# Residual layer norm spread over Vector, Scalar and GpSimd, and a later node-feature load in the first convolution

A Trainium2 kernel in raw Bass, reviewed for correctness before it was run.

## The reference

~~~python
import numpy as np
import jax
import jax.numpy as jnp
def _softmax(x, axis=-1):
    return jax.nn.softmax(x, axis=axis)
def _gelu(x):
    return jax.nn.gelu(x, approximate=True)
def _silu(x):
    return jax.nn.silu(x)
def _sigmoid(x):
    return jax.nn.sigmoid(x)
def _layernorm(x, axis=-1, eps=1e-05):
    m = jnp.mean(x, axis=axis, keepdims=True)
    v = jnp.var(x, axis=axis, keepdims=True)
    return (x - m) / jnp.sqrt(v + eps)
def _scatter_add(tgt, idx, src, axis=0):
    return tgt.at[idx].add(src)
def _segment_sum(src, seg, n):
    return jax.ops.segment_sum(src, seg, n)
kernel_name = 'mk_gnn_resnorm_d2_gnn_r8_24be26'
def setup_inputs(seed: int=0):
    np.random.seed(seed)
    _w = jnp.asarray
    def _rec_inputs():
        import jax
        import jax.numpy as jnp
        _gk = jax.random.key(seed)
        x = -0.000202 + 1 * jax.random.normal(jax.random.fold_in(_gk, 1), (12500, 64), jnp.float32)
        _s = jax.random.randint(jax.random.fold_in(_gk, 2), (100000,), 0, 12500, jnp.int32)
        _d = jax.random.randint(jax.random.fold_in(_gk, 3), (100000,), 0, 12500, jnp.int32)
        _loop = jnp.arange(12500, dtype=jnp.int32)
        src = jnp.concatenate([_s, _d, _loop])
        dst = jnp.concatenate([_d, _s, _loop])
        _o = jnp.argsort(dst, stable=True)
        src = src[_o]
        dst = dst[_o]
        edge_attr_16 = -5.3897e-05 + 0.999841 * jax.random.normal(jax.random.fold_in(_gk, 11), (212500, 16), jnp.float32)
        return (x, src, dst, edge_attr_16)
    x, src, dst, edge_attr_16 = _rec_inputs()
    def _L0_gnn_setup():
        import jax, jax.numpy as jnp
        import numpy as np
        N, E, D, ED, H, O = (12500, 200000, 64, 16, 64, 64)
        key = jax.random.key(seed)
        ks = jax.random.split(key, 8)
        fan_in = 2 * D + ED
        s = 1.0 / np.sqrt(fan_in)
        return {'x': jax.random.normal(ks[0], (N, D), dtype=jnp.float32), 'edge_attr': jax.random.normal(ks[1], (E, ED), dtype=jnp.float32), 'edge_index': jax.random.randint(ks[2], (2, E), 0, N, dtype=jnp.int32), 'W1': jax.random.normal(ks[3], (fan_in, H), dtype=jnp.float32) * s, 'b1': jnp.zeros((H,), dtype=jnp.float32), 'W2': jax.random.normal(ks[4], (2 * H + ED, H), dtype=jnp.float32) * s, 'b2': jnp.zeros((H,), dtype=jnp.float32), 'W3': jax.random.normal(ks[5], (2 * H + ED, O), dtype=jnp.float32) * s, 'b3': jnp.zeros((O,), dtype=jnp.float32)}
    _L0_gnn_all = _L0_gnn_setup()
    _L0_gnn_in = {k: v for k, v in _L0_gnn_all.items() if k in ('W1', 'b1', 'W2', 'b2', 'W3', 'b3')}
    del _L0_gnn_all
    def _L1_gnn_setup():
        import jax, jax.numpy as jnp
        import numpy as np
        N, E, F, FE, L = (6250, 100000, 64, 16, 2)
        AVG_DEG_LOG = float(np.log(17.0))
        EPS_STD = 1e-05
        EPS_BN = 1e-05
        def _pna_layer(x, src, dst, edge_attr, We, be, Wp, bp, Wo, bo, Wl, bl, g, b):
            n = x.shape[0]
            e = edge_attr @ We.T + be
            m = jnp.concatenate([x[dst], x[src], e], axis=-1) @ Wp.T + bp
            ones = jnp.ones((m.shape[0],), x.dtype)
            cnt = jax.ops.segment_sum(ones, dst, n)
            ssum = jax.ops.segment_sum(m, dst, n)
            denom = jnp.maximum(cnt, 1.0)[:, None]
            mean = ssum / denom
            mean_sq = jax.ops.segment_sum(m * m, dst, n) / denom
            std = jnp.sqrt(jnp.maximum(mean_sq - mean * mean, 0.0) + EPS_STD)
            mn = jax.ops.segment_min(m, dst, n)
            mn = jnp.where(jnp.isfinite(mn), mn, 0.0)
            mx = jax.ops.segment_max(m, dst, n)
            mx = jnp.where(jnp.isfinite(mx), mx, 0.0)
            agg = jnp.concatenate([mean, mn, mx, std, ssum], axis=-1)
            deg = jnp.maximum(cnt, 1.0)[:, None]
            amp = jnp.log(deg + 1.0) / AVG_DEG_LOG
            att = AVG_DEG_LOG / jnp.log(deg + 1.0)
            out = jnp.concatenate([agg, agg * amp, agg * att], axis=-1)
            out = jnp.concatenate([x, out], axis=-1) @ Wo.T + bo
            out = out @ Wl.T + bl
            mu = out.mean(axis=0)
            var = out.var(axis=0)
            out = (out - mu) / jnp.sqrt(var + EPS_BN) * g + b
            return jax.nn.relu(out)
        key = jax.random.key(seed)
        ks = jax.random.split(key, 13)
        s = 0.05
        return {'x': jax.random.normal(ks[0], (N, F), jnp.float32), 'edge_index': jax.random.randint(ks[1], (2, E), 0, N, dtype=jnp.int32), 'edge_attr': jax.random.normal(ks[2], (E, FE), jnp.float32), 'W_edge': s * jax.random.normal(ks[3], (L, F, FE), jnp.float32), 'b_edge': s * jax.random.normal(ks[4], (L, F), jnp.float32), 'W_pre': s * jax.random.normal(ks[5], (L, F, 3 * F), jnp.float32), 'b_pre': s * jax.random.normal(ks[6], (L, F), jnp.float32), 'W_post': s * jax.random.normal(ks[7], (L, F, 16 * F), jnp.float32), 'b_post': s * jax.random.normal(ks[8], (L, F), jnp.float32), 'W_lin': s * jax.random.normal(ks[9], (L, F, F), jnp.float32), 'b_lin': s * jax.random.normal(ks[10], (L, F), jnp.float32), 'bn_gamma': jnp.ones((L, F), jnp.float32), 'bn_beta': jnp.zeros((L, F), jnp.float32)}
    _L1_gnn_all = _L1_gnn_setup()
    _L1_gnn_in = {k: v for k, v in _L1_gnn_all.items() if k in ('W_edge', 'b_edge', 'W_pre', 'b_pre', 'W_post', 'b_post', 'W_lin', 'b_lin', 'bn_gamma', 'bn_beta')}
    del _L1_gnn_all
    return {'x': x, 'src': src, 'dst': dst, 'edge_attr_16': edge_attr_16, 'L0_gnn_W1': _L0_gnn_in['W1'], 'L0_gnn_b1': _L0_gnn_in['b1'], 'L0_gnn_W2': _L0_gnn_in['W2'], 'L0_gnn_b2': _L0_gnn_in['b2'], 'L0_gnn_W3': _L0_gnn_in['W3'], 'L0_gnn_b3': _L0_gnn_in['b3'], 'L1_gnn_W_edge': _L1_gnn_in['W_edge'], 'L1_gnn_b_edge': _L1_gnn_in['b_edge'], 'L1_gnn_W_pre': _L1_gnn_in['W_pre'], 'L1_gnn_b_pre': _L1_gnn_in['b_pre'], 'L1_gnn_W_post': _L1_gnn_in['W_post'], 'L1_gnn_b_post': _L1_gnn_in['b_post'], 'L1_gnn_W_lin': _L1_gnn_in['W_lin'], 'L1_gnn_b_lin': _L1_gnn_in['b_lin'], 'L1_gnn_bn_gamma': _L1_gnn_in['bn_gamma'], 'L1_gnn_bn_beta': _L1_gnn_in['bn_beta']}
def reference(x, src, dst, edge_attr_16, L0_gnn_W1, L0_gnn_b1, L0_gnn_W2, L0_gnn_b2, L0_gnn_W3, L0_gnn_b3, L1_gnn_W_edge, L1_gnn_b_edge, L1_gnn_W_pre, L1_gnn_b_pre, L1_gnn_W_post, L1_gnn_b_post, L1_gnn_W_lin, L1_gnn_b_lin, L1_gnn_bn_gamma, L1_gnn_bn_beta):
    import jax
    import jax.numpy as jnp
    def _L0_gnn_ref(x, edge_attr, edge_index, W1, b1, W2, b2, W3, b3):
        import jax, jax.numpy as jnp
        import numpy as np
        N, E, D, ED, H, O = (12500, 200000, 64, 16, 64, 64)
        src = edge_index[0]
        dst = edge_index[1]
        n_nodes = x.shape[0]
        def conv(h, W, b):
            m = jnp.concatenate([h[dst], h[src], edge_attr], axis=1) @ W + b
            return jax.ops.segment_sum(m, dst, num_segments=n_nodes)
        h = jax.nn.relu(conv(x, W1, b1))
        h = jax.nn.relu(conv(h, W2, b2))
        return conv(h, W3, b3)
    def _L1_gnn_ref(x, edge_index, edge_attr, W_edge, b_edge, W_pre, b_pre, W_post, b_post, W_lin, b_lin, bn_gamma, bn_beta):
        import jax, jax.numpy as jnp
        import numpy as np
        N, E, F, FE, L = (6250, 100000, 64, 16, 2)
        AVG_DEG_LOG = float(np.log(17.0))
        EPS_STD = 1e-05
        EPS_BN = 1e-05
        def _pna_layer(x, src, dst, edge_attr, We, be, Wp, bp, Wo, bo, Wl, bl, g, b):
            n = x.shape[0]
            e = edge_attr @ We.T + be
            m = jnp.concatenate([x[dst], x[src], e], axis=-1) @ Wp.T + bp
            ones = jnp.ones((m.shape[0],), x.dtype)
            cnt = jax.ops.segment_sum(ones, dst, n)
            ssum = jax.ops.segment_sum(m, dst, n)
            denom = jnp.maximum(cnt, 1.0)[:, None]
            mean = ssum / denom
            mean_sq = jax.ops.segment_sum(m * m, dst, n) / denom
            std = jnp.sqrt(jnp.maximum(mean_sq - mean * mean, 0.0) + EPS_STD)
            mn = jax.ops.segment_min(m, dst, n)
            mn = jnp.where(jnp.isfinite(mn), mn, 0.0)
            mx = jax.ops.segment_max(m, dst, n)
            mx = jnp.where(jnp.isfinite(mx), mx, 0.0)
            agg = jnp.concatenate([mean, mn, mx, std, ssum], axis=-1)
            deg = jnp.maximum(cnt, 1.0)[:, None]
            amp = jnp.log(deg + 1.0) / AVG_DEG_LOG
            att = AVG_DEG_LOG / jnp.log(deg + 1.0)
            out = jnp.concatenate([agg, agg * amp, agg * att], axis=-1)
            out = jnp.concatenate([x, out], axis=-1) @ Wo.T + bo
            out = out @ Wl.T + bl
            mu = out.mean(axis=0)
            var = out.var(axis=0)
            out = (out - mu) / jnp.sqrt(var + EPS_BN) * g + b
            return jax.nn.relu(out)
        src, dst = (edge_index[0], edge_index[1])
        for l in range(L):
            x = _pna_layer(x, src, dst, edge_attr, W_edge[l], b_edge[l], W_pre[l], b_pre[l], W_post[l], b_post[l], W_lin[l], b_lin[l], bn_gamma[l], bn_beta[l])
        return x
    edge_index = jnp.stack([src, dst])
    x = _layernorm(x + _L0_gnn_ref(x, edge_attr_16, edge_index, L0_gnn_W1, L0_gnn_b1, L0_gnn_W2, L0_gnn_b2, L0_gnn_W3, L0_gnn_b3), axis=-1)
    x = _layernorm(x + _L1_gnn_ref(x, edge_index, edge_attr_16, L1_gnn_W_edge, L1_gnn_b_edge, L1_gnn_W_pre, L1_gnn_b_pre, L1_gnn_W_post, L1_gnn_b_post, L1_gnn_W_lin, L1_gnn_b_lin, L1_gnn_bn_gamma, L1_gnn_bn_beta), axis=-1)
    return x
_drawn_inputs = setup_inputs
def setup_inputs(seed=0):
    import zlib
    import numpy as np
    out = dict(_drawn_inputs(seed))
    spreads = {'L0_gnn_b1': (0.0, 0.1),
     'L0_gnn_b2': (0.0, 0.537),
     'L0_gnn_b3': (0.0, 0.8),
     'L1_gnn_bn_gamma': (1.0, 0.2),
     'L1_gnn_bn_beta': (0.0, 0.1)}
    factors = {'L1_gnn_b_edge': 4.025, 'L1_gnn_b_post': 8.0, 'L1_gnn_b_lin': 8.0}
    for name, (base, spread) in spreads.items():
        noise = np.random.default_rng([zlib.crc32(name.encode()), seed]).standard_normal(out[name].shape)
        drawn = base * np.exp(spread * noise) if base else spread * noise
        out[name] = jnp.asarray(drawn.astype(out[name].dtype))
    for name, factor in factors.items():
        out[name] = (out[name] * factor).astype(out[name].dtype)
    return out
~~~

## The kernel before

This version passed the check below.

Parts that the change does not touch are left out, as marked.

~~~python
from contextlib import ExitStack
import numpy as np
import concourse.bass as bass
from concourse import mybir
F32 = mybir.dt.float32
I32 = mybir.dt.int32
I16 = mybir.dt.int16
BF16 = mybir.dt.bfloat16
ALU = mybir.AluOpType
ACT = mybir.ActivationFunctionType
AX_X = mybir.AxisListType.X
N, E, D, FE = 12500, 212500, 64, 16
P = 128
G = 8
H = 2
J = G // H
GE = G * P
SLOTS = 4
NG = -(-E // (GE * SLOTS)) * SLOTS
EP = NG * GE
CH = 512
NCH = -(-N // CH)
NP = NCH * CH
assert N + P <= NP
B = CH // P
BLOCKS = -(-N // P)
TURNS = NG // SLOTS
KC = D + FE + 1
RESET = -float(2.0 ** 127)
EPS_LN = 1e-5
EPS_STD = 1e-5
EPS_BN = 1e-5
AVG_LOG = float(np.log(17.0))
LAYERS = 2
def gate(eng):
    eng.nop(nofuse=True)
class Chip:
# ... lines 38 to 40 left out
    def scope(self, ctx):
# ... lines 42 to 44 left out
        sb = lambda name, shape, dt=F32: ctx.enter_context(nc.sbuf_tensor(name + tag, shape, dt))
        ps = lambda name, shape, dt=F32: ctx.enter_context(nc.psum_tensor(name + tag, shape, dt))
        sems = []
        def sem(name):
            sems.append(nc.alloc_semaphore(name + tag))
# ... lines 50 to 65 left out
class WeightSteps:
# ... lines 67 to 114 left out
    def scalar(self, nc, act):
# ... lines 116 to 135 left out
        nc.scalar.activation(w.post_bias[:, :], p_e[0:D, 2 * D:2 * D + 1], ACT.Identity,
                             bias=self.bl_c[:, 0:1]).then_inc(self.s_done, 1)
    def vector(self, v):
        v.memset(self.be_c[D:, :], 1.0).then_inc(self.s_one, 1)
        v.memset(self.w.post[D:, 2, D:], 0.0).then_inc(self.s_one, 1)
def prepare(chip, dst_pad, flags, ws, weights):
    nc = chip.nc
    halves = [(t, min(P, NG - t * P)) for t in range(-(-NG // P))]
    with ExitStack() as ctx:
# ... lines 145 to 191 left out
        @block.gpsimd
        def _(pool):
            pool.memset(chip.ident[:, :], 0.0).then_inc(s_zero, 1)
            pool.iota(chip.ramp[:, :], [[1, P]], base=0, channel_multiplier=0,
                      allow_small_or_imprecise_dtypes=True)
            pool.iota(chip.shifts[:, :], [[-P, NP // P]], base=0, channel_multiplier=0,
                      allow_small_or_imprecise_dtypes=True)
            pool.wait_ge(s_zero, 1)
            pool.affine_select(out=chip.ident[:, :], in_=chip.ident[:, :], compare_op=ALU.not_equal,
                               fill=1.0, base=0, pattern=[[-1, P]], channel_multiplier=1).then_inc(s_ident, 1)
            for step in steps[1:]:
                step.load(pool)
        @block.vector
        def _(v):
            done = [0]
            def then(ins, wait=True):
                done[0] += 1
                ins.then_inc(s_v, 1)
# ... lines 210 to 215 left out
            for t, n in halves:
                then(v.tensor_copy(first[0:n, t:t + 1], cur[0:n, t, 0:1]), wait=t == 1)
            for t, n in halves:
                v.tensor_scalar(rel[0:n, t, :], cur[0:n, t, :], first[0:n, t:t + 1], None, ALU.subtract)\
                 .then_inc(s_table, 1)
            v.wait_ge(s_nxt, 32)
            for t, n in halves:
                then(v.tensor_tensor(change[0:n, t, :], cur[0:n, t, :], nxt[0:n, t, :], ALU.not_equal))
                v.wait_ge(s_table, t + 2)
                then(v.scalar_tensor_tensor(out=mark[0:n, t, :], in0=rel[0:n, t, :], scalar=1.0,
                                            in1=change[0:n, t, :], op0=ALU.add, op1=ALU.mult))
                v.tensor_scalar(last[0:n, t, :], mark[0:n, t, :], -1.0, None, ALU.add).then_inc(s_table, 1)
            v.wait_ge(s_prev, 32)
            for t, n in halves:
# ... lines 230 to 235 left out
            v.memset(chip.blocks[:, 2 + ends.shape[-1]:], BLOCKS)
            then(v.tensor_tensor(span[:, 0, :], rows[:, 1, :], rows[:, 0, :], ALU.subtract))
            then(v.tensor_scalar(span[:, 1, :], span[:, 0, :], 7, None, ALU.arith_shift_right))
            v.memset(wf[:, 0, 0:1], 1.0)
            v.memset(wf[:, 5, 0:1], 0.0)
            v.tensor_copy(wf[:, 5, 1:], span[:, 1, :])
            v.tensor_scalar(wf[:, 0, 1:], span[:, 1, :], 1.0, None, ALU.add)
            v.memset(chip.regs[:, 2, 0:1], N)
            v.tensor_copy(chip.regs[:, 2, 1:], rows[:, 0, :])
            then(v.memset(wf[:, 1, :], 1.0))
            v.tensor_copy(chip.regs[:, 0, :], wf[:, 0, :])
            then(v.tensor_tensor_scan(wf[:, 2, :], wf[:, 1, :], wf[:, 5, :], 0.0, ALU.mult, ALU.add))
            then(v.tensor_tensor(wf[:, 3, :], wf[:, 2, :], wf[:, 5, :], ALU.subtract))
            v.tensor_copy(chip.regs[:, 1, :], wf[:, 3, :])
        turns = [(tile, t, n) for tile in (rel, last) for t, n in halves]
# ... lines 251 to 280 left out
def build_hot(chip, v, hot, table, entry, beyond=None):
    for j in range(G):
# ... lines 283 to 285 left out
        else:
            ins = v.tensor_scalar(hot[:, j, :], chip.ramp[:, :], column, chip.shifts[:, bass.ds(beyond, 1)],
                                  ALU.subtract, ALU.is_equal)
    return ins
def load_entry(chip, eng, row, entry, low, high):
# ... lines 291 to 305 left out
class DegreeSteps:
# ... lines 307 to 314 left out
    def scalar(self, nc, act):
# ... lines 316 to 319 left out
        act.wait_ge(self.s_max, 2)
        nc.scalar.activation(d[:, 6, :], d[:, 5, :], ACT.Ln, bias=self.one[:, 0:1]).then_inc(self.s_log, 1)
        act.wait_ge(self.s_rows, 4)
        for n in range(1, 5):
            act.dma_start(self.view(n), d[:, n, :]).then_inc(self.s_out, 16)
        act.wait_ge(self.s_out, 64)
    def vector(self, v):
# ... lines 327 to 331 left out
        v.wait_ge(self.s_max, 2)
        v.reciprocal(d[:, 1, :], d[:, 5, :]).then_inc(self.s_rows, 1)
        v.wait_ge(self.s_log, 1)
        v.reciprocal(d[:, 7, :], d[:, 6, :]).then_inc(self.s_max, 1)
        v.tensor_scalar(d[:, 4, :], d[:, 6, :], 1.0 / AVG_LOG, None, ALU.mult).then_inc(self.s_rows, 1)
        v.wait_ge(self.s_max, 3)
        v.tensor_scalar(d[:, 3, :], d[:, 7, :], AVG_LOG, None, ALU.mult).then_inc(self.s_rows, 1)
def conv_pass(chip, table, src_pad, ea_pad, W, bias, out_rows, relu, first=False,
              degree_rows=None):
    nc = chip.nc
    acc = chip.acc
    M = KC if first else D
    with ExitStack() as ctx:
# ... lines 345 to 378 left out
        s_part = sem("s_part")
        s_added = sem("s_added")
        s_hot_x = sem("s_hot_x")
        s_part_x = sem("s_part_x")
        s_added_x = sem("s_added_x")
        block = ctx.enter_context(nc.Block())
        degrees = DegreeSteps(sb, sem, acc, degree_rows) if degree_rows is not None else None
        h_row = lambda c: chip.h[:, bass.ds(c, 1), :].rearrange("p a f -> p (a f)")
        @block.sync
        def _(sp):
            def store(c):
                sp.wait_ge(s_h, c + 2)
                gate(sp)
                sp.dma_start(out_rows[bass.ds(c * P, P), :], h_row(c)).then_inc(s_out, 16)
            with sp.Fori(0, NG // SLOTS) as k:
                for r in range(SLOTS):
                    g = k * SLOTS + r
                    sp.wait_ge(s_hot, g + 1)
                    sp.dma_start(idx[:, r, :].rearrange("p (h j) -> p h j", h=H),
                                 edge_views(src_pad, g)).then_inc(s_idx[r], 16)
                    if first:
                        for h in range(H):
                            sp.dma_start(data[:, r, J * h:J * h + J, D:D + FE],
                                         ea_pad[bass.ds(g * GE + h * J * P, J * P), :]
                                         .rearrange("(p j) f -> p j f", p=P)).then_inc(s_ea[r], 16)
                if out_rows is not None:
                    finished_blocks(chip, sp, k - 1, store)
            if out_rows is not None:
                finished_blocks(chip, sp, TURNS - 1, store)
                sp.wait_ge(s_out, 16 * BLOCKS)
        @block.gpsimd
        def _(pool):
            with pool.Fori(0, NG // SLOTS) as k:
                for r in range(SLOTS):
                    pool.wait_ge(s_idx[r], k * 16 + 16)
                    gate(pool)
                    for j in range(G):
                        pool.indirect_dma_start(
                            out=data[:, r, j, 0:D], out_offset=None, in_=table[:, :],
                            in_offset=bass.IndirectOffsetOnAxis(ap=idx[:, r, j:j + 1], axis=0),
                        ).then_inc(s_row[r], 16)
        @block.scalar
        def _(act):
            act.dma_start(wa[:, :], W[0:D, :]).then_inc(s_w, 16)
            act.dma_start(wsum[0:D + FE, 0:D], W[D:, :]).then_inc(s_w, 16)
            act.dma_start(wsum[KC - 1:KC, 0:D], bias.rearrange("(a f) -> a f", a=1)).then_inc(s_w, 16)
            nc.scalar.copy(wsum[:, D:], chip.ident[0:KC, KC - 1:KC]).then_inc(s_pick, 1)
            if first:
                act.dma_start(chip.h[:, :, :], table.rearrange("(c p) f -> p c f", p=P))\
                   .then_inc(s_x, 16)
                act.wait_ge(s_x, 16)
            if degrees:
                degrees.scalar(nc, act)
            def stage(c):
                act.wait_ge(s_h, c + 1)
                nc.scalar.copy(h_in[:, :], h_row(c))
                nc.scalar.copy(sums[:, :], acc[0:KC, bass.ds(c * P, P)]).then_inc(s_copy, 1)
                act.wait_ge(s_h_turn, c + 1)
                nc.scalar.copy(h_t[:, :], p_turn[:, 0:P]).then_inc(s_h_t, 1)
            with act.Fori(0, TURNS) as k:
                def summed():
                    e = (k + 1) * SLOTS
                    total = (load_entry(chip, act, 0, e, 1, NP // P)
                             + load_entry(chip, act, 1, e, 0, NG * NP // P))
                    act.wait_ge(s_added, e + SLOTS)
                    act.wait_ge(s_added_x, act.snap(total.with_bounds(min_val=1, max_val=NG * NP // P)))
                finished_blocks(chip, act, k, stage, summed)
        @block.tensor
        def _(pe):
            def products(out, r):
                for j in range(G):
                    mm = pe.matmul(out[0:M, 0:P], data[:, r, j, 0:M], hot[:, r % 2, j, :],
                                   start=(j == 0), stop=(j == G - 1))
                return mm
            def convolve(c):
                pe.wait_ge(s_copy, c + 1)
                gate(pe)
                pe.transpose(p_turn[:, 0:P], h_in[:, :], chip.ident[:, :]).then_inc(s_h_turn, 1)
                pe.matmul(p_sums[:, 0:D + 1], sums[:, :], wsum[:, :], start=True, stop=True).then_inc(s_sums, 1)
                pe.wait_ge(s_h_t, c + 1)
                gate(pe)
                pe.matmul(p_own[:, 0:D], h_t[:, :], wa[:, :], start=True, stop=True).then_inc(s_conv, 1)
            pe.wait_ge(s_w, 48)
            pe.wait_ge(s_pick, 1)
            pe.wait_ge(s_ready, 1)
            with pe.Fori(0, NG // SLOTS) as k:
                for r in range(SLOTS):
                    g = k * SLOTS + r
                    pe.wait_ge(s_row[r], k * 16 * G + 16 * G)
                    if first:
                        pe.wait_ge(s_ea[r], k * 16 * H + 16 * H)
                    pe.wait_ge(s_hot, g + 3)
                    pe.wait_ge(s_added, g + SLOTS - 1)
                    gate(pe)
                    products(part[:, r % 2], r).then_inc(s_part, 1)
# ... lines 474 to 481 left out
        def _(v):
            def add(base, n, sums):
                at = v.snap((base + n * P).with_bounds(min_val=0, max_val=NP - P))
                return v.tensor_tensor(acc[0:M, bass.ds(at, P)], acc[0:M, bass.ds(at, P)], sums[0:M, 0:P], ALU.add)
            def finish(k, r, g):
                base = load_entry(chip, v, 2, g + 1, 0, N)
                v.wait_ge(s_part, g + 1)
                v.wait_ge(s_added, g + SLOTS)
                add(base, 0, part[:, r % 2]).then_inc(s_added, 1)
                def more(n, x):
                    if_ready = g + SLOTS + 1
                    v.wait_ge(s_added, if_ready)
                    build_hot(chip, v, hot[:, r % 2], chip.dst, g + 1, n).then_inc(s_hot_x, 1)
                    v.wait_ge(s_part_x, x)
                    add(base, n, part_x).then_inc(s_added_x, 1)
                    v.wait_ge(s_added_x, x + 1)
                further_windows(chip, v, g + 1, more)
# ... lines 499 to 501 left out
            v.memset(data[:, :, :, KC - 1:KC], 1.0).then_inc(s_ready, 1)
            v.memset(acc[0:M, :], 0.0).then_inc(s_added, SLOTS)
            v.memset(scratch[:, 0:1], 0.0).then_inc(s_added_x, 1)
            v.memset(scratch[:, 2:3], 0.0).then_inc(s_h, 1)
# ... lines 506 to 508 left out
            def body(k, r, ahead):
                g = k * SLOTS + r
                finish(k, r, g)
                if ahead:
                    build_hot(chip, v, hot[:, r % 2], chip.dst, g + 3).then_inc(s_hot, 1)
            def rows(c):
# ... lines 515 to 520 left out
                ins = v.scalar_tensor_tensor(out=out, in0=p_own[:, 0:D], scalar=cnt, in1=part_s[:, 0:D],
                                             op0=ALU.mult, op1=ALU.add)
                if relu:
                    ins.then_inc(s_pre, 1)
# ... lines 525 to 527 left out
            with v.Fori(0, last_k) as k:
                for r in range(SLOTS):
                    body(k, r, True)
                finished_blocks(chip, v, k, rows)
            for r in range(SLOTS):
                body(last_k, r, r < SLOTS - 2)
            finished_blocks(chip, v, last_k, rows)
def pipeline(eng, *stages):
    deep = max(lag for lag, _ in stages)
    start = deep + 2
    pairs = (NCH - start) // 2
    def turn(t):
        for lag, body in stages:
            if 0 <= t - lag < NCH:
                body(t - lag, (t - lag) % 2, (t - lag) // 2)
    for t in range(start):
        turn(t)
    with eng.Fori(0, pairs) as k:
        for t in (start, start + 1):
            for lag, body in stages:
                c = t - lag
                body(k * 2 + c, c % 2, k + c // 2)
    for t in range(start + 2 * pairs, NCH + deep):
        turn(t)
def reused(eng, sem, c):
    if not isinstance(c, int):
        eng.wait_ge(sem, c - 1)
    elif c >= 2:
        eng.wait_ge(sem, c - 1)
def stored(eng, sem, c, n):
    if not isinstance(c, int) or c >= 2:
        eng.wait_ge(sem, n * 16)
def spread(row, c, parts):
    return row[bass.ds(c * CH, CH)].rearrange("(a n) -> a n", a=1).broadcast_to([parts, CH])
def final_count(i):
    return 16 * ((NCH + 1 - i) // 2)
def rows_of(t, c):
    return t[bass.ds(c * CH, CH), :].rearrange("(b p) f -> p b f", p=P)
def residual_norm(chip, a, b_rows, out_rows, w=None, q_rows=None):
    nc = chip.nc
    PIECES = 5
    W = NP // P // PIECES
    with ExitStack() as ctx:
        sb, ps, sem = chip.scope(ctx)
        b = sb("b", [P, PIECES * W, D])
        sq = sb("sq", [P, W, D])
        mean = sb("mean", [P, PIECES, W])
        var = sb("var", [P, PIECES, W])
        eps = sb("eps", [P, 1])
        x_in = sb("x_in", [P, 2, B, D])
        x_t = sb("x_t", [D, 2, CH])
        q_stage = sb("q_stage", [P, 2, B, D])
        p_x = ps("p_x", [D, 2, CH])
        p_q = ps("p_q", [P, 2, CH])
        s_in = sem("s_in")
        s_turn = sem("s_turn")
        s_xt = sem("s_xt")
        s_q = sem("s_q")
        s_stage = sem("s_stage")
        s_q_out = [sem(f"s_q_out{i}") for i in (0, 1)]
        s_a = [sem(f"s_a{n}") for n in range(PIECES)]
        s_v = sem("s_v")
        s_sd = sem("s_sd")
        s_var = sem("s_var")
        s_norm = sem("s_norm")
        s_out = sem("s_out")
        block = ctx.enter_context(nc.Block())
        view = lambda t, n: t[n * W * P:(n + 1) * W * P, :].rearrange("(c p) f -> p c f", p=P)
        piece = lambda t, n: t[:, n * W:(n + 1) * W, :]
        @block.sync
        def _(sp):
            for n in range(PIECES):
                sp.dma_start(piece(b, n), view(b_rows, n)).then_inc(s_a[n], 16)
            for n in range(PIECES):
                sp.wait_ge(s_norm, n + 1)
                sp.dma_start(view(out_rows, n), piece(b, n)).then_inc(s_out, 16)
            if w:
                def store(c, i, n):
                    sp.wait_ge(s_stage, c + 1)
                    gate(sp)
                    sp.dma_start(rows_of(q_rows, c), q_stage[:, i]).then_inc(s_q_out[i], 16)
                pipeline(sp, (0, store))
                for i in (0, 1):
                    sp.wait_ge(s_q_out[i], final_count(i))
            sp.wait_ge(s_out, 16 * PIECES)
        @block.gpsimd
        def _(pool):
            def load(c, i, n):
                reused(pool, s_turn, c)
                gate(pool)
                pool.tensor_copy(x_in[:, i], b[:, bass.ds(c * B, B), :]).then_inc(s_in, 1)
            if w:
                pool.wait_ge(s_norm, PIECES)
                pipeline(pool, (0, load))
        @block.tensor
        def _(pe):
            def turn(c, i, n):
                pe.wait_ge(s_in, c + 1)
                reused(pe, s_xt, c)
                gate(pe)
                for m in range(B):
                    t = pe.transpose(p_x[:, i, m * P:(m + 1) * P], x_in[:, i, m, :], chip.ident[:, :])
                t.then_inc(s_turn, 1)
            def multiply(c, i, n):
                pe.wait_ge(s_xt, c + 1)
                reused(pe, s_stage, c)
                gate(pe)
                for m in range(B):
                    t = pe.matmul(p_q[:, i, m * D:(m + 1) * D], x_t[:, i, m * P:(m + 1) * P],
                                  w.source[:, :], start=True, stop=True)
                t.then_inc(s_q, 1)
            if w:
                pipeline(pe, (0, turn), (1, multiply))
        @block.scalar
        def _(act):
            for n in range(PIECES):
                act.wait_ge(s_var, n + 1)
                nc.scalar.activation(var[:, n, :], var[:, n, :], ACT.Sqrt, bias=eps[:, 0:1],
                                     scale=1.0 / D).then_inc(s_sd, 1)
            def copy_x(c, i, n):
                act.wait_ge(s_turn, c + 1)
                reused(act, s_q, c)
                nc.scalar.copy(x_t[:, i, :], p_x[:, i, :]).then_inc(s_xt, 1)
            def to_rows(c, i, n):
                act.wait_ge(s_q, c + 1)
                stored(act, s_q_out[i], c, n)
                nc.scalar.copy(q_stage[:, i, :, :],
                               p_q[:, i, 0:B * D].rearrange("p (b f) -> p b f", b=B)).then_inc(s_stage, 1)
            if w:
                pipeline(act, (0, copy_x), (2, to_rows))
        @block.vector
        def _(v):
            steps = [0]
            def then(ins):
                steps[0] += 1
                ins.then_inc(s_v, 1)
                v.wait_ge(s_v, steps[0])
            then(v.memset(eps[:, :], EPS_LN))
            def finish(n):
                v.wait_ge(s_sd, n + 1)
                then(v.reciprocal(var[:, n, :], var[:, n, :]))
                r3 = var[:, n, :].unsqueeze(2).broadcast_to([P, W, D])
                v.tensor_tensor(piece(b, n), piece(a, n), r3, ALU.mult).then_inc(s_norm, 1)
            for n in range(PIECES):
                v.wait_ge(s_a[n], 16)
                x = piece(a, n)
                then(v.tensor_tensor(x, x, piece(b, n), ALU.add))
                then(v.tensor_reduce(mean[:, n, :], x, AX_X, ALU.add))
                then(v.tensor_scalar(mean[:, n, :], mean[:, n, :], 1.0 / D, None, ALU.mult))
                m3 = mean[:, n, :].unsqueeze(2).broadcast_to([P, W, D])
                then(v.tensor_tensor(x, x, m3, ALU.subtract))
                then(v.tensor_tensor(sq[:, :, :], x, x, ALU.mult))
                v.tensor_reduce(var[:, n, :], sq[:, :, :], AX_X, ALU.add).then_inc(s_var, 1)
                if n:
                    finish(n - 1)
            finish(PIECES - 1)
def pna_pass(chip, w, q_rows, src_pad, ea_t, flags):
    nc = chip.nc
    acc = chip.acc2
    with ExitStack() as ctx:
        sb, ps, sem = chip.scope(ctx)
        idx = sb("idx", [P, SLOTS, G], I32)
        data = sb("data", [P, SLOTS, G, D])
        feat = sb("feat", [FE, 2, GE])
        flag = sb("flag", [1, 2, GE], BF16)
        ones = sb("ones", [1, P], BF16)
        t3 = sb("t3", [P, SLOTS, G, 3, D])
        reset = sb("reset", [P, 2, GE], BF16)
        run = sb("run", [P, 2, GE])
        back = sb("back", [P, G, P])
        hot = sb("hot", [P, 2, 2, G, P])
        scratch = sb("scratch", [1, 8])
        p_feat = ps("p_feat", [P, CH])
        p_flag = ps("p_flag", [P, GE])
        p_turn = ps("p_turn", [P, GE])
        p_back = ps("p_back", [P, GE])
        part = ps("part", [P, 2, 2, P])
        s_idx = [sem(f"s_idx{r}") for r in range(SLOTS)]
        s_edge = [sem(f"s_edge{i}") for i in (0, 1)]
        s_row = [sem(f"s_row{r}") for r in range(SLOTS)]
        s_ready = sem("s_ready")
        s_feat = sem("s_feat")
        s_t = sem("s_t")
        s_flag = sem("s_flag")
        s_reset = sem("s_reset")
        s_split = sem("s_split")
        s_turn = sem("s_turn")
        s_run = sem("s_run")
        s_back = sem("s_back")
        s_bcopy = sem("s_bcopy")
        s_hot = sem("s_hot")
        s_part = sem("s_part")
        s_added = sem("s_added")
        s_hot_x = sem("s_hot_x")
        s_part_x = sem("s_part_x")
        s_added_x = sem("s_added_x")
        block = ctx.enter_context(nc.Block())
        last_k = NG // SLOTS - 1
        def turns(eng, body):
            with eng.Fori(0, last_k) as k:
                for r in range(SLOTS):
# ... lines 729 to 743 left out
        @block.gpsimd
        def _(pool):
            with pool.Fori(0, NG // SLOTS) as k:
                for r in range(SLOTS):
                    pool.wait_ge(s_idx[r], k * 16 + 16)
                    gate(pool)
                    for j in range(G):
                        pool.indirect_dma_start(
                            out=data[:, r, j, :], out_offset=None, in_=q_rows[:, :],
                            in_offset=bass.IndirectOffsetOnAxis(ap=idx[:, r, j:j + 1], axis=0),
                        ).then_inc(s_row[r], 16)
        @block.tensor
        def _(pe):
# ... lines 757 to 790 left out
            def sum_stage(e, slot, turn=None):
                par = slot % 2
                turn_back(e, par)
                pe.wait_ge(s_hot, e + 1)
                pe.wait_ge(s_added, e + 1)
                gate(pe)
                sums(0, slot, par)
# ... lines 798 to 828 left out
        def _(act):
# ... lines 830 to 833 left out
            def split(g, r):
                act.wait_ge(s_t, g + 1 + SLOTS)
                t = t3[:, r, :, 1, :]
                nc.scalar.mul(t3[:, r, :, 0, :], t, -1.0)
                nc.scalar.activation(t3[:, r, :, 2, :], t, ACT.Square).then_inc(s_split, 1)
            def copy_back(e):
                act.wait_ge(s_back, e + 1)
# ... lines 841 to 854 left out
        def _(v):
            def make_t(k, r):
# ... lines 857 to 859 left out
                v.tensor_tensor(t3[:, r, :, 1, :], data[:, r, :, :],
                                p_feat[:, :].rearrange("p (j f) -> p j f", j=G), ALU.add).then_inc(s_t, 1)
            def add(base, n, x):
                at = v.snap((base + n * P).with_bounds(min_val=0, max_val=NP - P))
                return v.tensor_tensor(acc[:, :, bass.ds(at, P)], acc[:, :, bass.ds(at, P)], part[:, x], ALU.add)
            def finish(e, par):
                base = load_entry(chip, v, 2, e, 0, N)
                v.wait_ge(s_part, e + 1)
                v.wait_ge(s_added, e + 1)
                add(base, 0, 0).then_inc(s_added, 1)
                def more(n, x):
                    v.wait_ge(s_added, e + 2)
                    build_hot(chip, v, hot[:, par, 0], chip.dst, e, n)
                    build_hot(chip, v, hot[:, par, 1], chip.last, e, n).then_inc(s_hot_x, 1)
                    v.wait_ge(s_part_x, x)
                    add(base, n, 1).then_inc(s_added_x, 1)
                    v.wait_ge(s_added_x, x + 1)
                further_windows(chip, v, e, more)
            def body(k, r, has_next):
# ... lines 879 to 886 left out
                v.tensor_tensor_scan(run[:, r % 2, :], reset[:, r % 2, :], p_turn[:, :],
                                     run[:, (r + 1) % 2, GE - 1:GE], ALU.add, ALU.max).then_inc(s_run, 1)
                finish(i, (r + 1) % 2)
            for n, (s, count) in enumerate(((s_t, SLOTS), (s_flag, 2), (s_reset, 1), (s_bcopy, 1), (s_added_x, 1))):
                v.memset(scratch[:, n:n + 1], 0.0).then_inc(s, count)
# ... lines 892 to 894 left out
            v.memset(run[:, 1, :], 0.0).then_inc(s_run, 1)
            v.memset(acc[:, :, :], 0.0).then_inc(s_added, 1)
            make_t(0, 0)
            turns(v, body)
            finish(NG, 1)
def pna_nodes(chip, w, x_rows, rows):
    nc = chip.nc
# ... lines 902 to 904 left out
    with ExitStack() as ctx:
# ... lines 906 to 913 left out
        mom = sb("mom", [P, 2, CH])
        var = sb("var", [P, 2, CH])
        stat_a = sb("stat_a", [P, 2, CH])
        stat_b = sb("stat_b", [P, 2, CH])
# ... lines 918 to 953 left out
        def _(pe):
# ... lines 955 to 966 left out
            def post(c, i, n):
                pe.wait_ge(s["stats"], c + 1)
                pe.wait_ge(s["sd"], c + 1)
                pe.wait_ge(s["xc"], c + 1)
                reused(pe, s["y"], c)
# ... lines 972 to 979 left out
        def _(act):
# ... lines 981 to 989 left out
            def squares(c, i, n):
                act.wait_ge(s["mom"], c + 1)
                reused(act, s["sd"], c)
                nc.scalar.activation(var[high, i, :], mom[low, i, :], ACT.Square).then_inc(s["sq"], 1)
            def copy_x(c, i, n):
                act.wait_ge(s["xt"], c + 1)
                reused(act, s["post"], c)
                nc.scalar.copy(stat_c[high, i, :], xt[0:D, i, :]).then_inc(s["xc"], 1)
            def deviation(c, i, n):
                act.wait_ge(s["var"], c + 1)
                reused(act, s["post"], c)
                nc.scalar.activation(stat_b[high, i, :], var[high, i, :], ACT.Sqrt,
                                     bias=eps[high, 0:1]).then_inc(s["sd"], 1)
            act.wait_ge(s["eps"], 1)
            pipeline(act, (3, copy_x), (2, node_part), (1, features), (3, deviation), (2, squares))
        @block.gpsimd
        def _(pool):
            def scale_node_part(c, i, n):
                pool.wait_ge(s["pn"], c + 1)
                pool.wait_ge(s_deg[i], n * 32 + 32)
                reused(pool, s["post"], c)
                pool.tensor_tensor(has[:, i, :], has[:, i, :], pn[:, i, :], ALU.mult).then_inc(s["hasp"], 1)
                pool.tensor_tensor(stat_c[low, i, :], cnt[:, i, :], pn[low, i, :], ALU.mult).then_inc(s["cp"], 1)
            pipeline(pool, (3, scale_node_part))
        @block.vector
        def _(v):
            span = lambda c: bass.ds(c * CH, CH)
            def moments(c, i, n):
                v.wait_ge(s_rden[i], n * 16 + 16)
                reused(v, s["stats"], c)
                reused(v, s["sq"], c)
                v.tensor_tensor(mom[:, i, :], acc[:, 0, span(c)], rden[:, i, :], ALU.mult).then_inc(s["mom"], 1)
            def variance(c, i, n):
                v.wait_ge(s["sq"], c + 1)
                v.scalar_tensor_tensor(out=var[high, i, :], in0=var[high, i, :], scalar=-1.0,
                                       in1=mom[high, i, :], op0=ALU.mult, op1=ALU.add).then_inc(s["dv"], 1)
                v.wait_ge(s["dv"], c + 1)
                v.tensor_scalar(var[high, i, :], var[high, i, :], 0.0, None, ALU.max).then_inc(s["var"], 1)
            def stats(c, i, n):
                v.wait_ge(s["hasp"], c + 1)
# ... lines 1030 to 1034 left out
                v.tensor_tensor(stat_c[low, i, :], stat_c[low, i, :], acc[low, 0, span(c)], ALU.add)\
                 .then_inc(s["stats"], 1)
            def scale(c, i, n):
                v.wait_ge(s["post"], c + 1)
                v.wait_ge(s_sc[i], n * 32 + 32)
                if not isinstance(c, int) or c >= 1:
                    v.wait_ge(s["zsum"], c)
                v.tensor_tensor(z[:, 0, :], scales[high, i, :], p_wide[high, i, :], ALU.mult)
                v.tensor_tensor(z[:, 1, :], scales[low, i, :], p_att[:, i, :], ALU.mult).then_inc(s["zz"], 1)
                v.wait_ge(s["zz"], c + 1)
                if not isinstance(c, int) or c >= 1:
                    v.wait_ge(s["y"], c)
                v.tensor_tensor(z_sum[:, :], z[:, 0, :], z[:, 1, :], ALU.add).then_inc(s["zsum"], 1)
                v.wait_ge(s["zsum"], c + 1)
                v.wait_ge(s["stats"], c + 1)
                v.scalar_tensor_tensor(out=acc[low, 0, span(c)], in0=p_wide[low, i, :],
                                       scalar=w.post_bias[:, 0:1], in1=z_sum[:, :],
                                       op0=ALU.add, op1=ALU.add).then_inc(s["y"], 1)
            v.memset(xt[D:, :, :], 1.0)
            v.memset(eps[:, :], EPS_STD).then_inc(s["eps"], 1)
            pipeline(v, (5, scale), (3, variance), (3, stats), (1, moments))
def batch_norm(chip, w, out_rows=None, out_chip=None, next_w=None, q_rows=None):
    nc = chip.nc
    x = chip.acc2[0:D, 0, 0:N]
    HALF = N // 2
    with ExitStack() as ctx:
# ... lines 1061 to 1085 left out
        def _(act):
# ... lines 1087 to 1090 left out
            nc.scalar.activation(chip.acc2[0:D, 1, 0:N], x, ACT.Square, bias=c[:, 1:2],
                                 accum_out=c[:, 2:3]).then_inc(s_sq, 1)
            act.wait_ge(s_sq, 1)
            nc.scalar.activation(c[:, 3:4], c[:, 2:3], ACT.Sqrt, bias=c[:, 5:6], scale=1.0 / N).then_inc(s_sd, 1)
            def normalise(c, i, n):
                reused(act, s_q if next_w else s_turn, c)
                nc.scalar.activation(xt[:, i, :], chip.acc2[0:D, 0, bass.ds(c * CH, CH)], ACT.Relu,
                                     bias=shift[:, 0:1], scale=scale[:, 0:1]).then_inc(s_x, 1)
            def q_to_rows(c, i, n):
                act.wait_ge(s_q, c + 1)
# ... lines 1101 to 1124 left out
        def _(v):
            v.memset(c[:, 5:6], EPS_BN)
            v.tensor_reduce(total[:, 0:1], x[:, 0:HALF], AX_X, ALU.add).then_inc(s_v, 1)
            v.wait_ge(s_v, 1)
            v.wait_ge(s_half, 1)
            v.tensor_tensor(c[:, 0:1], total[:, 0:1], total[:, 1:2], ALU.add).then_inc(s_v, 1)
            v.wait_ge(s_v, 2)
            v.tensor_scalar(c[:, 1:2], c[:, 0:1], -1.0 / N, None, ALU.mult).then_inc(s_mean, 1)
            v.wait_ge(s_sd, 1)
            v.reciprocal(c[:, 4:5], c[:, 3:4]).then_inc(s_v, 1)
            v.wait_ge(s_v, 3)
            v.tensor_tensor(scale[:, :], c[:, 4:5], w.gamma[:, :], ALU.mult).then_inc(s_v, 1)
            v.wait_ge(s_v, 4)
            v.scalar_tensor_tensor(out=shift[:, :], in0=scale[:, :], scalar=c[:, 1:2], in1=w.beta[:, :],
                                   op0=ALU.mult, op1=ALU.add).then_inc(s_scale, 1)
            def to_rows(c, i, n):
                v.wait_ge(s_turn, c + 1)
# ... lines 1142 to 1166 left out
def gnn(nc, x_pad, src_pad, dst_pad, ea_pad, ea_t, W1, b1, W2, b2, W3, b3, We, be, Wp, bp, Wo, bo, Wl, bl,
        bn_g, bn_b, out):
    chip = Chip(nc)
    flags = nc.dram_tensor("flags", [EP], BF16, kind="Internal").ap()
    rows = nc.dram_tensor("node_rows", [5, NP], F32, kind="Internal").ap()
    h1 = nc.dram_tensor("h1_rows", [BLOCKS * P, D], F32, kind="Internal").ap()
    h2 = nc.dram_tensor("h2_rows", [BLOCKS * P, D], F32, kind="Internal").ap()
    x1 = nc.dram_tensor("x1_rows", [NP, D], F32, kind="Internal").ap()
    x2 = nc.dram_tensor("x2_rows", [NP, D], F32, kind="Internal").ap()
    q_rows = nc.dram_tensor("q_rows", [NP, D], F32, kind="Internal").ap()
# ... lines 1177 to 1206 left out
_NAMES = ["L0_gnn_W1", "L0_gnn_b1", "L0_gnn_W2", "L0_gnn_b2", "L0_gnn_W3", "L0_gnn_b3",
          "L1_gnn_W_edge", "L1_gnn_b_edge", "L1_gnn_W_pre", "L1_gnn_b_pre", "L1_gnn_W_post",
          "L1_gnn_b_post", "L1_gnn_W_lin", "L1_gnn_b_lin", "L1_gnn_bn_gamma", "L1_gnn_bn_beta"]
def kernel(**inputs):
# ... lines 1211 to 1230 left out
    for name, a in arrays_in.items():
        arrays[f"in_{name}"] = a
        args.append(nc.dram_tensor(f"in_{name}", a.shape, _mybir.dt.from_np(a.dtype), kind="ExternalInput").ap())
    args.append(nc.dram_tensor("out_0", (NP, D), _mybir.dt.float32, kind="ExternalOutput").ap())
# ... lines 1235 to 1238 left out
~~~

## The change

The residual layer norm ran nearly all its arithmetic on the Vector engine. The new version sends the squares to Scalar and the final multiply by the reciprocal deviation to GpSimd. The five pieces then move through a pipeline in which Vector centres piece n, reduces the squares of piece n-1 and inverts the deviation of piece n-2. In the first convolution, the bulk load of node rows into `chip.h` now waits until the first four edge groups have been added, so that it does not compete with the opening gathers.

~~~diff
--- before.py
+++ after.py
@@ -423,8 +423,9 @@
             act.dma_start(wsum[0:D + FE, 0:D], W[D:, :]).then_inc(s_w, 16)
             act.dma_start(wsum[KC - 1:KC, 0:D], bias.rearrange("(a f) -> a f", a=1)).then_inc(s_w, 16)
             nc.scalar.copy(wsum[:, D:], chip.ident[0:KC, KC - 1:KC]).then_inc(s_pick, 1)
             if first:
+                act.wait_ge(s_added, 2 * SLOTS)
                 act.dma_start(chip.h[:, :, :], table.rearrange("(c p) f -> p c f", p=P))\
                    .then_inc(s_x, 16)
                 act.wait_ge(s_x, 16)
             if degrees:
@@ -569,11 +570,13 @@
     W = NP // P // PIECES
     with ExitStack() as ctx:
         sb, ps, sem = chip.scope(ctx)
         b = sb("b", [P, PIECES * W, D])
-        sq = sb("sq", [P, W, D])
+        sq = sb("sq", [P, 2, W, D])
         mean = sb("mean", [P, PIECES, W])
         var = sb("var", [P, PIECES, W])
+        sd = sb("sd", [P, PIECES, W])
+        rsd = sb("rsd", [P, PIECES, W])
         eps = sb("eps", [P, 1])
         x_in = sb("x_in", [P, 2, B, D])
         x_t = sb("x_t", [D, 2, CH])
         q_stage = sb("q_stage", [P, 2, B, D])
@@ -587,8 +590,11 @@
         s_q_out = [sem(f"s_q_out{i}") for i in (0, 1)]
         s_a = [sem(f"s_a{n}") for n in range(PIECES)]
         s_v = sem("s_v")
         s_sd = sem("s_sd")
+        s_center = sem("s_center")
+        s_sq = sem("s_sq")
+        s_rsd = sem("s_rsd")
         s_var = sem("s_var")
         s_norm = sem("s_norm")
         s_out = sem("s_out")
         block = ctx.enter_context(nc.Block())
@@ -615,8 +621,12 @@
             def load(c, i, n):
                 reused(pool, s_turn, c)
                 gate(pool)
                 pool.tensor_copy(x_in[:, i], b[:, bass.ds(c * B, B), :]).then_inc(s_in, 1)
+            for m in range(PIECES):
+                pool.wait_ge(s_rsd, m + 1)
+                r3 = rsd[:, m, :].unsqueeze(2).broadcast_to([P, W, D])
+                pool.tensor_tensor(piece(b, m), piece(a, m), r3, ALU.mult).then_inc(s_norm, 1)
             if w:
                 pool.wait_ge(s_norm, PIECES)
                 pipeline(pool, (0, load))
         @block.tensor
@@ -639,12 +649,18 @@
             if w:
                 pipeline(pe, (0, turn), (1, multiply))
         @block.scalar
         def _(act):
-            for n in range(PIECES):
-                act.wait_ge(s_var, n + 1)
-                nc.scalar.activation(var[:, n, :], var[:, n, :], ACT.Sqrt, bias=eps[:, 0:1],
-                                     scale=1.0 / D).then_inc(s_sd, 1)
+            for n in range(PIECES + 1):
+                if n < PIECES:
+                    act.wait_ge(s_center, n + 1)
+                    if n >= 2:
+                        act.wait_ge(s_var, n - 1)
+                    nc.scalar.activation(sq[:, n % 2], piece(a, n), ACT.Square).then_inc(s_sq, 1)
+                if n:
+                    act.wait_ge(s_var, n)
+                    nc.scalar.activation(sd[:, n - 1, :], var[:, n - 1, :], ACT.Sqrt, bias=eps[:, 0:1],
+                                         scale=1.0 / D).then_inc(s_sd, 1)
             def copy_x(c, i, n):
                 act.wait_ge(s_turn, c + 1)
                 reused(act, s_q, c)
                 nc.scalar.copy(x_t[:, i, :], p_x[:, i, :]).then_inc(s_xt, 1)
@@ -662,26 +678,29 @@
                 steps[0] += 1
                 ins.then_inc(s_v, 1)
                 v.wait_ge(s_v, steps[0])
             then(v.memset(eps[:, :], EPS_LN))
-            def finish(n):
-                v.wait_ge(s_sd, n + 1)
-                then(v.reciprocal(var[:, n, :], var[:, n, :]))
-                r3 = var[:, n, :].unsqueeze(2).broadcast_to([P, W, D])
-                v.tensor_tensor(piece(b, n), piece(a, n), r3, ALU.mult).then_inc(s_norm, 1)
-            for n in range(PIECES):
+            def center(n):
                 v.wait_ge(s_a[n], 16)
                 x = piece(a, n)
                 then(v.tensor_tensor(x, x, piece(b, n), ALU.add))
                 then(v.tensor_reduce(mean[:, n, :], x, AX_X, ALU.add))
                 then(v.tensor_scalar(mean[:, n, :], mean[:, n, :], 1.0 / D, None, ALU.mult))
                 m3 = mean[:, n, :].unsqueeze(2).broadcast_to([P, W, D])
-                then(v.tensor_tensor(x, x, m3, ALU.subtract))
-                then(v.tensor_tensor(sq[:, :, :], x, x, ALU.mult))
-                v.tensor_reduce(var[:, n, :], sq[:, :, :], AX_X, ALU.add).then_inc(s_var, 1)
-                if n:
-                    finish(n - 1)
-            finish(PIECES - 1)
+                v.tensor_tensor(x, x, m3, ALU.subtract).then_inc(s_center, 1)
+            def variance(n):
+                v.wait_ge(s_sq, n + 1)
+                v.tensor_reduce(var[:, n, :], sq[:, n % 2], AX_X, ALU.add).then_inc(s_var, 1)
+            def invert(n):
+                v.wait_ge(s_sd, n + 1)
+                v.reciprocal(rsd[:, n, :], sd[:, n, :]).then_inc(s_rsd, 1)
+            for n in range(PIECES + 2):
+                if n < PIECES:
+                    center(n)
+                if 0 <= n - 1 < PIECES:
+                    variance(n - 1)
+                if 0 <= n - 2:
+                    invert(n - 2)
 def pna_pass(chip, w, q_rows, src_pad, ea_t, flags):
     nc = chip.nc
     acc = chip.acc2
     with ExitStack() as ctx:
~~~

## The check

The check is the build for the chip, then a run in the instruction-level simulator with its race detector on. The run must end, and the outputs must be finite and agree with the reference within bounds. The ways it can end:

A. it passes
B. a data race: two accesses to the same memory (SBUF, PSUM or DRAM) that nothing orders, a PSUM bank conflict among them
C. a semaphore race: a wait that different increments can meet, or an increment or clear that is not ordered with a wait and can change what the wait sees
D. deadlock or hang: instructions wait on each other for ever, whether the build finds the cycle, the simulator stops, or the run times out
E. NaN or inf turns up in an output or on the way
F. wrong values: finite, but they differ from the reference by more than the check allows
G. a read of memory that was never written or still holds another tile's data, or an access out of bounds
H. the build refuses the kernel: no space, an operand or instruction that the hardware rules do not allow, or a check of the builder such as low-precision accumulation
I. the chip stops the program with an error

## The review, before the run

**Convolution wait.** Scalar now stops at `act.wait_ge(s_added, 2 * SLOTS)`, which is 8. The memset of `acc` gives 4, and each `add(base, 0, ...)` gives 1, so the fourth group supplies the eighth count. All these increments come from Vector. Each add is preceded by `v.wait_ge(s_added, g + SLOTS)`, so only one increment can meet the wait.

The doubt is a cycle. Before its first `finished_blocks`, Vector runs bodies 0 to 3 and needs `s_part` and `s_part_x` from PE. PE needs `s_w`, `s_pick`, `s_ready`, the gathers and `s_hot`. Scalar issues the `s_w` DMAs and the `s_pick` copy ahead of the new wait. SP's turn 0 needs `s_hot` alone, apart from an empty block list at k - 1. The same threshold already stands in `summed` at k = 0, where `e + SLOTS` is 8.

`degrees.vector` waits for Scalar's `s_log`, which would close a cycle if degrees ran in the first pass. Degrees need the finished count row of `acc`, and the first pass zeroes that row (`M = KC`). They therefore belong to a later pass.

**`chip.h`.** Scalar reads it in `stage`, after `act.wait_ge(s_x, 16)`. Vector's `rows` and SP's `store` follow `stage` through PE and `s_conv`. The later load overtakes no writer in the visible code.

**Norm, Vector against Scalar.**
- Vector runs n = 0..6: center n, variance n-1, invert n-2. Scalar runs n = 0..5: Square n, then Sqrt n-1.
- At Vector n = 2, `variance(1)` needs `s_sq` 2, given at Scalar n = 1 after `s_center` 2. `invert(0)` needs `s_sd` 1, which needs `s_var` 1 from Vector n = 1.
- At n = 5, `variance(4)` needs `s_sq` 5, given at Scalar n = 4 after `s_center` 5 and `s_var` 3.
- At n = 6, `invert(4)` needs `s_sd` 5, which needs `s_var` 5, already given. There is no cycle.
- `s_center`, `s_sq`, `s_var`, `s_sd`, `s_rsd` and `s_norm` each total 5 and are each waited to 5.

**Buffers.**
- `sq` has two halves. Square n rewrites the half of n-2 after `act.wait_ge(s_var, n - 1)`, which is the count left by `variance(n-2)`. Safe.
- `mean`, `var`, `sd` and `rsd` have a slice per piece, so no slice is used twice. The old in-place Sqrt and reciprocal are gone.
- `eps` is waited on through `s_v` before Vector goes on, and Scalar reads it only after `s_var`.
- The subtract into `a` no longer waits on `s_v`, but its readers follow `s_center`. Square is direct, and GpSimd comes through `s_sq`, `s_var`, `s_sd` and `s_rsd`. Vector's next operations touch other memory.
- GpSimd overwrites `piece(b, m)` after `s_rsd` m+1. The DMA in and Vector's residual add precede that: `s_a[m]` was awaited and the add went through `then`.
- SP stores piece n after `s_norm` n+1. The increments now all come from GpSimd, in queue order.
- The Trainium skill's GPSIMD reference says consecutive Pool instructions are no barrier between cores. `load` still follows `pool.wait_ge(s_norm, PIECES)`, and both sides work per partition.

**Space and legality.** `sq` grows from 5,120 to 10,240 bytes per partition, and `sd` and `rsd` add 400 each. The norm's visible buffers come to about 46 KB, well under `pna_pass` at about 78 KB. PSUM is unchanged. GpSimd touches SBUF alone, and `pna_nodes` already uses an fp32 `pool.tensor_tensor`. Shapes are `[P, 20, 64]` throughout. Square without a bias already appears in `split`.

**Numerics.** The formula is the same: the sum of squares, then `Sqrt` with scale 1/D and bias 1e-5, then the reciprocal. Zero padding rows give a finite deviation.

**Least trusted.** The new Scalar wait, because the Vector prologue and `DegreeSteps` are partly out of view.

A 92%, B 2%, C 1%, D 3%, E 0.4%, F 0.6%, G 0.3%, H 0.6%, I 0.1%

Forecast: A.

## The result

The version passed the check.

## Which parts matter

Each of these was run through the same check:

- the change without its part at lines 643 to 646 (from `for n in range(PIECES):`) of the kernel before: deadlocked ("DeadlockException: Deadlock detected! / simulate(): machine quiescent with 29 timeline(s) still parked — deadlock: /   core 0 I-5931: parked on SemWait { wait: SyncWait { sync_type: semaphore, id: 118, ant_name: Some("s_norm_9"), wait_mode: sem_ge_imm, wait_value: Some(1), wait_reg: None }, receive_overhead_ns: 0 }")
- the change without its part at lines 666 to 683 (from `def finish(n):`) of the kernel before: was refused by the build ("AssertionError: tensor_tensor free size mismatch: AP[0] has 2560 elements per partition, AP[1] has 1280 elements per partition /   line 1251, in kernel: gnn(nc, *args) /   line 1211, in gnn: residual_norm(chip, chip.h, x_pad, x1, ws[0], q_rows)")

## Why

**Norm pipeline.** The new parts hang together through semaphore counts. Vector's turn n runs `center(n)`, `variance(n - 1)`, `invert(n - 2)`. Scalar's turn n runs Square n, then Sqrt n-1. When Vector asks for `s_sd` n-1 in `invert(n - 2)`, the Sqrt concerned stands in Scalar's turn n-1. It comes after Square n-1, which needs `s_center` n, and Vector gave that one turn earlier. Had `invert(n - 1)` been placed ahead of `center(n)`, Scalar would wait at Square n for `s_center` n+1 while Vector waited for the Sqrt behind it (not run).

The run with the old Scalar loop shows the dependence. Vector does `center(0)` and `center(1)`, then stops in `variance(0)` at `v.wait_ge(s_sq, n + 1)`, which asks for 1. The only increments of `s_sq` are in the part taken out. The old Scalar loop waits for `s_var` 1, which stands behind Vector's wait. GpSimd then lacks `s_rsd` 1. SP is left at its first `sp.wait_ge(s_norm, n + 1)`, which fits the report: `s_norm_9`, wait value 1.

**`sq`.** It has two halves because Square n may run while `variance(n - 1)` still reads. Square n reuses the half of piece n-2. The line `act.wait_ge(s_var, n - 1)` orders this, but the same queue had already waited for `s_var` n-1 ahead of Sqrt n-2, one turn earlier. The guard is therefore redundant as written. With a single half, neither wait would cover `variance(n - 1)`, and Square n would race with it (not run).

The run with the old Vector code shows the new shape instead. Its `sq[:, :, :]` now has 2 x 20 x 64 = 2560 elements against 1280 in `x`, and the build refuses it with just those numbers.

**`a` and `b`.** The subtract into `a` signals `s_center` and is no longer waited on by Vector. Square reads `a` after that count. GpSimd reads it at the end of the chain `s_center`, `s_sq`, `s_var`, `s_sd`, `s_rsd`. GpSimd writes `piece(b, m)` after `s_rsd`, so the load and Vector's residual add, waited on through `then`, are behind it. SP's store and GpSimd's later `load` wait on `s_norm`. Every slice of `var`, `sd` and `rsd` is written once.

**Convolution wait.** The memset gives `s_added` 4, and each base add gives 1, so `2 * SLOTS` is met by the add of group 3. That is the last group before Vector's first `finished_blocks`. Scalar has already issued the weight loads and `s_pick` that PE needs. A threshold of 9 would need group 4, which Vector reaches only after `finished_blocks` of turn 0. If a block ends there, `rows` needs Scalar's `stage`, and both would wait for ever (not run). A block holds on average 128 x 17 = 2176 edges and four groups hold 4096, so a block ending there is likely.

**Not settled.** No run is shown with any single ordering wait removed. Where `degrees` runs, and the Vector prologue, are not printed. Only the pass itself speaks for them.

## On a chip

The Trainium skill's ScalarE: Activation LUTs gives sqrt a generation budget of 65536 ULP, though it measured at most 58 on [1,2), so the deviation should be compared with the reference on hardware. This rests on that skill page; nothing shown here was run on a chip.

## The review in hindsight

The forecast was right. What decided it was counting both pipelines turn by turn, in particular that `invert(0)` needs `s_sd` 1, "which needs `s_var` 1 from Vector n = 1", and that six semaphores each total 5. The deadlock without the Scalar part fits `s_sq` being a link in that chain, though the report names only `s_norm_9`. The convolution threshold of 8 was also derived correctly from the memset's 4 and four adds.

One point was left out, without harm. The review rightly orders the reuse of `sq` by `act.wait_ge(s_var, n - 1)`, but does not say that this wait is redundant. Scalar's preceding turn already waited for the same count ahead of its Sqrt, so the new guard adds nothing. Reading the two `s_var` waits of consecutive turns side by side would have shown it.

The claim that degrees belong to a later pass was an inference from the row count `M = KC`. The pass is consistent with it but does not show the call.

## What to carry to other kernels

When work moves from one engine to another, write both engines' turns side by side and check that each wait is met by something the other engine reaches without needing a later step of the first. Taking out the new producer of a semaphore, as the run with the old Scalar loop did, leaves the consumer parked, and the report may name a wait far down the chain. When a buffer gains a dimension, check every user of it against the new shape; the run with the old Vector code was refused for that.
